# A change to a kernel

A Trainium2 kernel in raw Bass. Each change is traced through the code before it is run; then its result is given, and at the end why.

## The inputs

From the reference program:

~~~python
kernel_name = 'mk_sandwich_d2_jaxref_r8_7d4318'
~~~

The reference program's inputs, by name, type and shape:

~~~text
L0_attn_hidden_states: float32 [4, 256, 512]
L0_attn_W_in: float32 [2048, 512]
L0_attn_conv_w: float32 [1024, 4]
L0_attn_conv_b: float32 [1024]
L0_attn_W_x: float32 [64, 1024]
L0_attn_W_dt: float32 [1024, 32]
L0_attn_b_dt: float32 [1024]
L0_attn_A_log: float32 [1024, 16]
L0_attn_D: float32 [1024]
L0_attn_W_out: float32 [512, 1024]
L0_ffn_gate_w: int32 [1376, 512]
L0_ffn_gate_s: float32 [1376]
L0_ffn_up_w: int32 [1376, 512]
L0_ffn_up_s: float32 [1376]
L0_ffn_down_w: int32 [512, 1376]
L0_ffn_down_s: float32 [512]
L1_attn_Wq: float32 [4096, 512]
L1_attn_Wkr: float32 [512, 512]
L1_attn_Wdk: float32 [512, 512]
L1_attn_Wupk: float32 [512, 512]
L1_attn_Wupv: float32 [1024, 512]
L1_attn_Wo: float32 [512, 4096]
L1_ffn_w1: float32 [1792, 512]
L1_ffn_mean_w1: float32 [1792, 512]
L1_ffn_w2: float32 [512, 1792]
L1_ffn_mean_w2: float32 [512, 1792]
L1_ffn_w3: float32 [1792, 512]
L1_ffn_mean_w3: float32 [1792, 512]
~~~

## The kernel

This version passes the check below. Parts that the changes do not touch are left out, as marked.

~~~python
import numpy as np
import concourse.bass as bass
from concourse import mybir
F32 = mybir.dt.float32
F32R = mybir.dt.float32r
I32 = mybir.dt.int32
ALU = mybir.AluOpType
ACT = mybir.ActivationFunctionType
AX_X = mybir.AxisListType.X
P = 128
BATCH, SEQ, DM = 4, 256, 512
TOK = BATCH * SEQ
TT = TOK // P
KM = DM // P
HALF = 512
D_IN, N_ST, K_CONV, RANK = 1024, 16, 4, 32
KI = D_IN // P
NX = RANK + 2 * N_ST
F0 = 11
F1 = 14
FF0, FF1 = 1376, 1792
HEADS, GROUPS, HD = 32, 8, 128
HPG = HEADS // GROUPS
QT = SEQ // P
ROPE_HALF = 32
RMS_EPS, LN_EPS = 1e-6, 1e-5
N_DIFF = FF1 * DM
DIFF_COLS = N_DIFF // P
NEG = -1.0e30
C_ID, C_COS, C_SIN = 0, P, P + SEQ
C_COSK, C_SINK, C_MASK, C_END = P + 2 * SEQ, P + 3 * SEQ, P + 4 * SEQ, 2 * P + 4 * SEQ
V_CW = 0
V_CB = V_CW + KI * K_CONV
V_BDT = V_CB + KI
V_AL = V_BDT + KI
V_D = V_AL + BATCH * KI * N_ST
V_END = V_D + BATCH * KI
N_SUMS = 8
KB = 1024
class Places:
    def __init__(self, nc, tag, start, end):
        self.nc, self.tag, self.at, self.end = nc, tag, start, end
    def __call__(self, name, shape, dt=F32):
        size = int(np.prod(shape[1:])) * 4
        t = self.nc.alloc_sbuf_tensor_at(f"{self.tag}_{name}", list(shape), dt, offset=self.at)
        self.at += (size + 31) // 32 * 32
        assert self.at <= self.end, (self.tag, name, self.at - self.end)
        return t
class Stretches:
    def __init__(self, nc, *stretches):
        self.places = [Places(nc, f"stretch{i}", a, b) for i, (a, b) in enumerate(stretches)]
    def __call__(self, name, shape, dt=F32):
        size = int(np.prod(shape[1:])) * 4
        for p in self.places:
            if p.at + size <= p.end:
                return p(name, shape, dt)
        raise ValueError(f"no room for {name}")
class Signals:
    def __init__(self, nc):
        self.nc, self.held = nc, []
    def __call__(self, name):
        self.held.append(self.nc.alloc_semaphore(name))
        return self.held[-1]
    def close(self):
        self.nc.clear_and_free_semaphores(self.held)
        self.nc.all_engine_barrier()
def at_least(eng, sem, value):
    if isinstance(value, int) and value <= 0:
        return
    eng.wait_ge(sem, value)
def paired_steps(eng, n, step, head=3, tail=0):
    pairs = (n - max(2, tail) - head) // 2
    for i in range(head):
        step(i, i % 2)
    if pairs > 0:
        with eng.Fori(0, pairs) as j:
            step(j * 2 + head, 1)
            step(j * 2 + head + 1, 0)
    for i in range(head + 2 * max(pairs, 0), n):
        step(i, i % 2)
def exists(i, n):
    return not isinstance(i, int) or 0 <= i < n
def f32(ap):
    return ap.bitcast(F32)
def by_batch(ap):
    return ap.rearrange("p (b t) -> p b t", b=BATCH)
def cols(i, width):
    return bass.ds(i * width, width)
# ... lines 89 to 93 left out
        @block.sync
        def _(sp):
            xv = x_in.rearrange("(t p) c -> p t c", p=P)
            sp.dma_start(M.x[:, 0:1, :], xv[:, 0:1, :]).then_inc(loaded, 16)
            sp.wait_ge(loaded, 32)
        @block.scalar
        def _(act):
            act.dma_start(M.const[:, 0:P], consts[:, 0:P]).then_inc(loaded, 16)
        @block.gpsimd
        def _(pool):
            nc.gpsimd.memset(M.half[:, :], -0.5).then_inc(made, 1)
            nc.gpsimd.memset(M.ones[:, :], 1.0).then_inc(made, 1)
            pool.wait_ge(made, 2)
    signals.close()
def finish_phase(nc, tag, M, place, K, hidden=None, gate=None, w_raw=None, acc=None,
                 out_scale=None, last_out=None, norm_only=False, ahead=(), x_loads=()):
    signals = Signals(nc)
    sem = lambda n: signals(f"{tag}_{n}")
    proj = hidden is not None
    split_w, split_wl = sem("w_hi"), sem("w_lo")
    gated, h_hi, h_lo = sem("hidden_gated"), sem("hidden_hi"), sem("hidden_lo")
    y_ready, scaled = sem("y_ready"), sem("y_scaled")
    y_stats, y_moments, y_var, y_rstd, y_normed = (sem("y_stats"), sem("y_moments"), sem("y_var"),
                                                   sem("y_rstd"), sem("y_normed"))
    x_new, x_stats, x_moments, x_var, x_rstd, xn_ready = (sem("x_new"), sem("x_stats"), sem("x_moments"),
                                                          sem("x_var"), sem("x_rstd"), sem("xn_ready"))
    ahead_in, x_in = sem("ahead_in"), [sem(f"x_in{i}") for i in range(len(x_loads))]
    transposed, x_hi, x_lo, stored = sem("transposed"), sem("x_hi"), sem("x_lo"), sem("stored")
    if proj:
        wh = place("wh", [P, K, DM], F32R)
        wl = place("wl", [P, K, DM], F32R)
        hh = [place(f"hh{i}", [P, K, P], F32R) for i in range(2)]
        hl = [place(f"hl{i}", [P, K, P], F32R) for i in range(2)]
        hg = [place(f"hg{i}", [P, K, P]) for i in range(2)] if gate is not None else None
    small = place("small", [P, 2, 32])
    tmp = place("tmp", [P, DM])
    xn = [place(f"xn{i}", [P, DM]) for i in range(2)]
    ident = M.const[:, C_ID:C_ID + P]
    ps_y = [M.ps[:, i, :] for i in range(2)]
    ps_t = [M.ps[:, 2 + i, :] for i in range(2)]
    store = last_out is not None
    lag = 1 if norm_only else 2
    def y_of(t, s):
        if not proj:
            return acc[:, bass.ds(t, 1), :].rearrange("p a c -> p (a c)")
        return tmp[:, :] if out_scale is not None else ps_y[s]
    def x_of(t):
        return M.x[:, t, :]
    with nc.Block() as block:
        @block.sync
        def _(sp):
            for i, (_, dst, src) in enumerate(x_loads):
                sp.dma_start(dst, src).then_inc(x_in[i], 16)
            for dst, src in ahead:
                sp.dma_start(dst, src).then_inc(ahead_in, 16)
            for t in range(TT if store else 0):
                sp.wait_ge(x_new, t + 1)
                sp.dma_start(last_out[t * P:(t + 1) * P, :], M.x[:, t, :]).then_inc(stored, 16)
            if store:
                sp.wait_ge(stored, 16 * TT)
            if ahead:
                sp.wait_ge(ahead_in, 16 * len(ahead))
        @block.tensor
        def _(pe):
            def transposes(t, s):
                at_least(pe, xn_ready, t + 1)
                at_least(pe, x_lo, t - 1)
                for c in range(KM):
                    mm = nc.tensor.transpose(ps_t[s][:, c * P:(c + 1) * P], xn[s][:, c * P:(c + 1) * P], ident)
                mm.then_inc(transposed, 1)
            def step(t, s):
                if proj and t < TT:
                    at_least(pe, h_hi, t + 1)
                    at_least(pe, h_lo, t + 1)
                    at_least(pe, scaled if out_scale is not None else y_normed, t - 1)
                    for k in range(K):
                        if isinstance(t, int) and t == 0:
                            pe.wait_ge(split_w, k + 1)
                            pe.wait_ge(split_wl, k + 1)
                        nc.tensor.matmul(ps_y[s], hh[s][:, k, :], wh[:, k, :], start=(k == 0), stop=False)
                        nc.tensor.matmul(ps_y[s], hh[s][:, k, :], wl[:, k, :], start=False, stop=False)
                        mm = nc.tensor.matmul(ps_y[s], hl[s][:, k, :], wh[:, k, :], start=False, stop=(k == K - 1))
                    mm.then_inc(y_ready, 1)
                if not store and t >= lag:
                    transposes(t - lag, (t - lag) % 2)
            for t in range(TT + (0 if store else lag)):
                step(t, t % 2)
        @block.scalar
        def _(act):
            def hidden_hi(t, s):
                at_least(act, y_ready, t - 1)
                src = hidden(t, s)
                if gate is not None:
                    at_least(act, gated, t + 1)
                    src = hg[s][:, :, :]
                nc.scalar.activation(hh[s][:, :, :], src, ACT.Copy).then_inc(h_hi, 1)
            def x_high(t, s):
                at_least(act, transposed, t + 1)
                nc.scalar.activation(M.xh[:, :, cols(t, P)], ps_t[s].rearrange("p (c q) -> p c q", c=KM), ACT.Copy).then_inc(x_hi, 1)
            def step(t, s):
                if proj and t + 1 < TT:
                    hidden_hi(t + 1, 1 - s)
                if not store and t > lag:
                    x_high(t - lag - 1, (t - lag - 1) % 2)
            if proj:
                hidden_hi(0, 0)
                for k in range(K):
                    nc.scalar.activation(wh[:, k, :], w_raw[:, k, :], ACT.Copy).then_inc(split_w, 1)
            for t in range(TT + (0 if store else lag + 1)):
                step(t, t % 2)
        @block.gpsimd
        def _(pool):
            def gating(t, s):
                if gate is not None and t < TT:
                    at_least(pool, h_lo, t - 1)
                    nc.gpsimd.tensor_tensor(hg[s][:, :, :], hidden(t, s), gate(t, s),
                                            ALU.mult).then_inc(gated, 1)
            def hidden_low(t, s):
                src = hidden(t, s) if gate is None else hg[s][:, :, :]
                at_least(pool, y_ready, t - 1)
                at_least(pool, h_hi, t + 1)
                nc.gpsimd.tensor_tensor(hl[s][:, :, :], src, f32(hh[s][:, :, :]), ALU.subtract).then_inc(h_lo, 1)
            def rstd(var, done, out, t, s, col):
                at_least(pool, var, t + 1)
                nc.gpsimd.tensor_tensor(small[:, s, out:out + 1], small[:, s, col:col + 1], M.half[:, :],
                                        ALU.pow).then_inc(done, 1)
            to_new = 0 if proj or norm_only else 1
            def step(t, s):
                if not norm_only and t < TT:
                    rstd(y_var, y_rstd, 9, t, s, 8)
                if proj and t + 2 < TT:
                    hidden_low(t + 2, s)
                if not store and 0 <= t - to_new < TT:
                    rstd(x_var, x_rstd, 25, t - to_new, (t - to_new) % 2, 24)
                if proj:
                    gating(t + 3, 1 - s)
            if proj:
                gating(0, 0)
                gating(1, 1)
                hidden_low(0, 0)
                hidden_low(1, 1)
                gating(2, 0)
            for t in range(TT + to_new):
                step(t, t % 2)
        @block.vector
        def _(dve):
            def x_norm(t, s):
                at_least(dve, x_rstd, t + 1)
                at_least(dve, transposed, t - 1)
                nc.vector.tensor_scalar(xn[s][:, :], x_of(t), small[:, s, 22:23], small[:, s, 25:26],
                                        ALU.subtract, ALU.mult).then_inc(xn_ready, 1)
            def x_low(t, s):
                dve.wait_ge(x_hi, t + 1)
                nc.vector.tensor_tensor(M.xl[:, :, cols(t, P)], ps_t[s].rearrange("p (c q) -> p c q", c=KM),
                                        f32(M.xh[:, :, cols(t, P)]), ALU.subtract).then_inc(x_lo, 1)
            def y_moments_of(t, s):
                if proj:
                    at_least(dve, y_ready, t + 1)
                y = y_of(t, s)
                if out_scale is not None:
                    at_least(dve, x_new, t)
                    nc.vector.tensor_tensor(y, ps_y[s], out_scale[:, :], ALU.mult).then_inc(scaled, 1)
                    at_least(dve, scaled, t + 1)
                nc.vector.bn_stats(small[:, s, 0:6], y).then_inc(y_stats, 1)
                at_least(dve, y_stats, t + 1)
                nc.vector.bn_aggr(small[:, s, 6:8], small[:, s, 0:6]).then_inc(y_moments, 1)
                at_least(dve, y_moments, t + 1)
                nc.vector.tensor_scalar(small[:, s, 8:9], small[:, s, 7:8], LN_EPS, None, ALU.add).then_inc(y_var, 1)
            def residual(t, s):
                at_least(dve, y_rstd, t + 1)
                at_least(dve, x_new, t)
                nc.vector.tensor_scalar(tmp[:, :], y_of(t, s), small[:, s, 6:7], small[:, s, 9:10],
                                        ALU.subtract, ALU.mult).then_inc(y_normed, 1)
                at_least(dve, y_normed, t + 1)
                nc.vector.tensor_tensor(x_of(t), x_of(t), tmp[:, :], ALU.add).then_inc(x_new, 1)
            def x_moments_of(t, s):
                if not norm_only:
                    at_least(dve, x_new, t + 1)
                for i, (first, _, _) in enumerate(x_loads):
                    if first == t:
                        dve.wait_ge(x_in[i], 16)
                nc.vector.bn_stats(small[:, s, 16:22], x_of(t)).then_inc(x_stats, 1)
                at_least(dve, x_stats, t + 1)
                at_least(dve, xn_ready, t - 1)
                nc.vector.bn_aggr(small[:, s, 22:24], small[:, s, 16:22]).then_inc(x_moments, 1)
                at_least(dve, x_moments, t + 1)
                nc.vector.tensor_scalar(small[:, s, 24:25], small[:, s, 23:24], LN_EPS, None, ALU.add).then_inc(x_var, 1)
            to_new = 0 if proj or norm_only else 1
            to_norm, to_low = to_new + 1, lag + 1
            def step(t):
                if not norm_only and t < TT:
                    y_moments_of(t, t % 2)
                if not (store or norm_only) and 0 <= t - to_norm < TT:
                    x_norm(t - to_norm, (t - to_norm) % 2)
                if 0 <= t - to_new < TT:
                    if not norm_only:
                        residual(t - to_new, (t - to_new) % 2)
                    if not store:
                        x_moments_of(t - to_new, (t - to_new) % 2)
                if norm_only and 0 <= t - to_norm < TT:
                    x_norm(t - to_norm, (t - to_norm) % 2)
                if not store and 0 <= t - to_low < TT:
                    x_low(t - to_low, (t - to_low) % 2)
            if proj:
                for k in range(K):
                    dve.wait_ge(split_w, k + 1)
                    nc.vector.tensor_tensor(wl[:, k, :], w_raw[:, k, :], f32(wh[:, k, :]), ALU.subtract).then_inc(split_wl, 1)
            for t in range(TT + max(to_norm, to_low)):
                step(t)
    signals.close()
def widen_phase(nc, tag, M, place, F, kind, raw_dram, base_dram=None, hidden=None,
                x_conv=None, gate=None, scales=None, coeff=None, second=None, diff=None, raw=None, base=None, ahead=()):
    signals = Signals(nc)
    sem = lambda n: signals(f"{tag}_{n}")
    raw_in, ahead_in = [sem("raw_in0"), sem("raw_in1")], sem("ahead_in")
    w_diff, w_sign, w_full, w_hi, w_lo = (sem("w_diff"), sem("w_sign"), sem("w_full"),
                                                  sem("w_hi"), sem("w_lo"))
    prod, first_done, second_done = sem("products"), sem("first_done"), sem("second_done")
    tap = sem("tap")
    d_in, d_sub, d_abs = [sem("diff_in0"), sem("diff_in1")], sem("diff_sub"), sem("diff_abs")
    WC = 2 * KM * P
    RC = WC + DM if kind == "diff" else WC
    wh = [place(f"wh{i}", [P, 2, KM, P], F32R) for i in range(2)]
    wl = [place(f"wl{i}", [P, 2, KM, P], F32R) for i in range(2)]
    mid = [place(f"mid{i}", [P, TOK]) for i in range(2 if kind != "diff" else 1)]
    if kind == "diff":
        full = [place(f"full{i}", [P, RC]) for i in range(2)]
    if diff is not None:
        DC = DIFF_COLS // N_SUMS
        dw = [place(f"dw{i}", [P, 3, DC]) for i in range(2)]
        dm = [place(f"dm{i}", [P, 3, DC]) for i in range(2)]
        tail = F - N_SUMS + 1
    else:
        tail = 0
    flat = lambda t: t[:, :, :, :].rearrange("p a k o -> p (a k o)")
    ps = [[M.ps[:, 4 * s + 2 * a:4 * s + 2 * a + 2, :].rearrange("p a c -> p (a c)") for a in range(2)] for s in range(2)]
    with nc.Block() as block:
        @block.sync
        def _(sp):
            def step(f, s):
                at_least(sp, w_full if kind == "diff" else w_lo, f - 1)
                if not (isinstance(f, int) and f < 2):
                    sp.dma_start(raw[s][:, :], raw_dram[:, cols(f, RC)]).then_inc(raw_in[s], 16)
                    if kind == "diff":
                        sp.dma_start(base[s][:, :], base_dram[:, cols(f, RC)]).then_inc(raw_in[s], 16)
                if diff is not None and exists(f, N_SUMS):
                    at_least(sp, d_abs, f * 3 - 3)
                    for a, (w, m) in enumerate(diff["pairs"]):
                        sp.dma_start(dw[s][:, a, :], w[:, cols(f, DC)]).then_inc(d_in[s], 16)
                        sp.dma_start(dm[s][:, a, :], m[:, cols(f, DC)]).then_inc(d_in[s], 16)
            paired_steps(sp, F, step, tail=tail)
            for dst, src in ahead:
                sp.dma_start(dst, src).then_inc(ahead_in, 16)
# ... lines 347 to 351 left out
        def _(pe):
            def step(f, s):
                at_least(pe, w_hi, f + 1)
                at_least(pe, w_lo, f + 1)
                at_least(pe, first_done, f - 1)
                at_least(pe, second_done, f - 1)
                for a in range(2):
                    for k in range(KM):
                        for w, x in ((wh, M.xh), (wh, M.xl), (wl, M.xh)):
                            for h in range(2):
                                mm = nc.tensor.matmul(ps[s][a][:, h * HALF:(h + 1) * HALF], w[s][:, a, k, :],
                                                      x[:, k, h * HALF:(h + 1) * HALF],
                                                      start=(k == 0 and w is wh and x is M.xh),
                                                      stop=(k == KM - 1 and w is wl))
                    mm.then_inc(prod, 1)
            paired_steps(pe, F, step)
        @block.scalar
        def _(act):
            def prepare(f, s):
                if kind == "diff":
                    at_least(act, w_diff, f + 1)
                    nc.scalar.activation(full[s][:, :], full[s][:, :], ACT.Sign).then_inc(w_sign, 1)
                    at_least(act, w_full, f + 1)
                    src = full[s][:, 0:WC]
                else:
                    at_least(act, raw_in[s], (f - s) * 8)
                    src = raw[s][:, 0:WC]
                at_least(act, prod, 2 * (f - 1))
                nc.scalar.activation(flat(wh[s]), src, ACT.Copy).then_inc(w_hi, 1)
            def differences(f, s):
                for a in range(3):
                    at_least(act, d_sub, 3 * f + a + 1)
                    nc.scalar.activation(dw[s][:, a, :], dw[s][:, a, :], ACT.Abs,
                                         accum_out=diff["sums"][:, a, bass.ds(f, 1)]).then_inc(d_abs, 1)
            def step(f, s):
                if exists(f + 1, F):
                    prepare(f + 1, 1 - s)
                if diff is not None and exists(f, N_SUMS):
                    differences(f, s)
                if kind == "ssm":
                    at_least(act, prod, 2 * f + 1)
                    at_least(act, first_done, f - 1)
                    nc.scalar.activation(mid[s][:, :], ps[s][0], ACT.Identity, bias=M.vec[:, bass.ds(f + V_CB, 1)],
                                         scale=M.vec[:, bass.ds(f * K_CONV + V_CW + K_CONV - 1, 1)]).then_inc(tap, 1)
                    at_least(act, prod, 2 * f + 2)
                    nc.scalar.activation(gate[:, :, cols(f, SEQ)], by_batch(ps[s][1]),
                                         ACT.Silu).then_inc(second_done, 1)
                    at_least(act, tap, 4 * f + 4)
                    nc.scalar.activation(x_conv[:, :, cols(f, SEQ)], by_batch(mid[s][:, :]),
                                         ACT.Silu).then_inc(first_done, 1)
                else:
                    m = mid[s % len(mid)]
                    at_least(act, prod, 2 * f + 1)
                    at_least(act, second_done, f - len(mid) + 1)
                    sc = scales[0][:, bass.ds(f, 1)] if kind == "int" else 1.0
                    nc.scalar.activation(m[:, :], ps[s][0], ACT.Silu, scale=sc).then_inc(first_done, 1)
            prepare(0, 0)
            paired_steps(act, F, step, tail=tail)
        @block.gpsimd
        def _(pool):
            def lows(f, s):
                if kind == "diff":
                    at_least(pool, w_full, f + 1)
                at_least(pool, w_hi, f + 1)
                src = full[s][:, 0:WC] if kind == "diff" else raw[s][:, 0:WC]
                nc.gpsimd.tensor_tensor(flat(wl[s]), src, f32(flat(wh[s])), ALU.subtract).then_inc(w_lo, 1)
            def difference(f, s):
                at_least(pool, raw_in[s], (f - s) * 16)
                at_least(pool, w_lo, f - 1)
                nc.gpsimd.tensor_tensor(full[s][:, :], raw[s][:, :], base[s][:, :], ALU.subtract).then_inc(w_diff, 1)
            def step(f, s):
                if kind != "int":
                    lows(f, s)
                if kind == "diff" and exists(f + 2, F):
                    difference(f + 2, s)
                if diff is not None and exists(f, N_SUMS):
                    at_least(pool, d_in[s], (f - s) * 48 + 96)
                    for a in range(3):
                        nc.gpsimd.tensor_tensor(dw[s][:, a, :], dw[s][:, a, :], dm[s][:, a, :], ALU.subtract).then_inc(d_sub, 1)
# ... lines 431 to 436 left out
        def _(dve):
            def int_lows(f, s):
                at_least(dve, w_hi, f + 1)
                nc.vector.tensor_tensor(flat(wl[s]), raw[s][:, :], f32(flat(wh[s])), ALU.subtract).then_inc(w_lo, 1)
            def whole(f, s):
                at_least(dve, w_sign, f + 1)
                for a, lo, hi in ((0, 0, WC // 2), (1, WC // 2, WC), (2, WC, RC)):
                    src = full[s][:, lo:hi]
                    dst = second[0][:, bass.ds(f, 1), :].rearrange("p a c -> p (a c)") if a == 2 else src
                    ins = nc.vector.scalar_tensor_tensor(dst, src, coeff[:, a:a + 1], base[s][:, lo:hi], ALU.mult, ALU.add)
                ins.then_inc(w_full, 1)
            def step(f, s):
                if kind == "int" and exists(f + 1, F):
                    int_lows(f + 1, 1 - s)
                if kind == "diff" and exists(f + 1, F):
                    whole(f + 1, 1 - s)
                if kind == "ssm":
                    m = mid[s][:, :].rearrange("p (b t) -> p b t", b=BATCH)
                    src = ps[s][0].rearrange("p (b t) -> p b t", b=BATCH)
                    for j in range(1, K_CONV):
                        at_least(dve, tap, 4 * f + j)
                        nc.vector.scalar_tensor_tensor(m[:, :, j:SEQ], src[:, :, 0:SEQ - j],
                                                       M.vec[:, bass.ds(f * K_CONV + V_CW + K_CONV - 1 - j, 1)],
                                                       m[:, :, j:SEQ], ALU.mult, ALU.add).then_inc(tap, 1)
                else:
                    at_least(dve, prod, 2 * f + 2)
                    at_least(dve, first_done, f + 1)
                    sc = scales[1][:, bass.ds(f, 1)] if kind == "int" else 1.0
                    nc.vector.scalar_tensor_tensor(hidden[:, bass.ds(f, 1), :].rearrange("p a c -> p (a c)"), ps[s][1],
                                                   sc, mid[s % len(mid)][:, :], ALU.mult, ALU.mult).then_inc(second_done, 1)
            if kind == "diff":
                whole(0, 0)
# ... lines 469 to 474 left out
def ssm_parameters(nc, M, place, x_conv, dt, bc_dram, wx, wdt, block_mean, bm, cm):
    signals = Signals(nc)
    sem = lambda n: signals(f"par_{n}")
# ... lines 478 to 490 left out
    with nc.Block() as block:
        @block.sync
        def _(sp):
            sp.wait_ge(normed, 2)
            for b in range(BATCH):
                sp.dma_start(bc_dram[b, :, :], ssm[RANK:NX, b * SEQ:(b + 1) * SEQ]).then_inc(stored, 16)
            sp.wait_ge(stored, 16 * BATCH)
            sp.dma_start(bm[:, :, :], bc_dram[0:1, 0:N_ST, :].broadcast_to((P, N_ST, SEQ))).then_inc(loaded, 16)
            sp.dma_start(cm[:, :, :], bc_dram[0:1, N_ST:2 * N_ST, :].broadcast_to((P, N_ST, SEQ))).then_inc(loaded, 16)
            sp.wait_ge(loaded, 32)
        @block.tensor
        def _(pe):
            def mean(h):
                pe.wait_ge(squared, h + 1)
                nc.tensor.matmul(ps_m[:, h * HALF:(h + 1) * HALF], block_mean[:, :],
                                 sq[:, h * HALF:(h + 1) * HALF], start=True, stop=True).then_inc(mean_ready, 1)
# ... lines 507 to 525 left out
        def _(act):
# ... lines 527 to 534 left out
            for f in range(KI):
                act.wait_ge(pre, f + 1)
                nc.scalar.activation(log1p[:, f * TOK:(f + 1) * TOK], ps_dt[f % 2], ACT.Abs,
                                     bias=M.vec[:, V_BDT + f:V_BDT + f + 1]).then_inc(magnitude, 1)
                act.wait_ge(magnitude, f + 1)
                nc.scalar.activation(log1p[:, f * TOK:(f + 1) * TOK], log1p[:, f * TOK:(f + 1) * TOK],
                                     ACT.Exp, scale=-1.0).then_inc(exped, 1)
            for f in range(KI):
                act.wait_ge(exped, f + 1)
                nc.scalar.activation(log1p[:, f * TOK:(f + 1) * TOK], log1p[:, f * TOK:(f + 1) * TOK],
                                     ACT.Ln, bias=1.0).then_inc(logged, 1)
        @block.vector
        def _(dve):
            nc.vector.memset(ssm[NX:P, :], 0.0).then_inc(pad_zero, 1)
            dve.wait_ge(a_exp, 1)
            nc.vector.tensor_scalar(M.vec[:, V_AL:V_D], M.vec[:, V_AL:V_D], -1.0, None, ALU.mult).then_inc(a_done, 1)
            for h in range(2):
                half = slice(h * HALF, (h + 1) * HALF)
                dve.wait_ge(mean_ready, h + 1)
                nc.vector.tensor_scalar(sq[:, half], ps_m[:, half], RMS_EPS, None, ALU.add).then_inc(eps_added, 1)
                dve.wait_ge(rooted, h + 1)
                nc.vector.reciprocal(sq[:, half], sq[:, half]).then_inc(inverse, 1)
                dve.wait_ge(inverse, h + 1)
                dve.wait_ge(kept, h + 1)
                nc.vector.tensor_tensor(ssm[0:NX, half], raw[:, half], sq[:, half], ALU.mult).then_inc(normed, 1)
            for f in range(KI):
                dve.wait_ge(magnitude, f + 1)
                bias = M.vec[:, V_BDT + f:V_BDT + f + 1]
                nc.vector.tensor_scalar(dt[:, :, f * SEQ:(f + 1) * SEQ], by_batch(ps_dt[f % 2]), bias, 0.0,
                                        ALU.add, ALU.max).then_inc(positive, 1)
            for f in range(KI):
                dve.wait_ge(logged, f + 1)
                dve.wait_ge(positive, f + 1)
                part = dt[:, :, f * SEQ:(f + 1) * SEQ]
                nc.vector.tensor_tensor(part, part, by_batch(log1p[:, f * TOK:(f + 1) * TOK]), ALU.add).then_inc(dt_done, 1)
    signals.close()
def scan_phase(nc, M, place, x_conv, dt, bc_dram, bm, cm, w_next, w_next_dram):
    signals = Signals(nc)
    sem = lambda n: signals(f"scan_{n}")
    NH, PIECES = N_ST // 2, 8
    NP = N_ST // PIECES
    W = NH * SEQ
    SLOTS = 4
# ... lines 578 to 587 left out
    ps_y = [M.ps[:, i, 0:SEQ] for i in range(2)]
    flat_x = x_conv[:, :, :].rearrange("p b c -> p (b c)")
    flat_dt = dt[:, :, :].rearrange("p b c -> p (b c)")
    def pairs(eng, body):
        body(0, 0)
        with eng.Fori(1, KI // 2) as j:
            body(0, j)
        with eng.Fori(1, BATCH) as b:
            with eng.Fori(0, KI // 2) as j:
                body(b, j)
    with nc.Block() as block:
        @block.sync
        def _(sp):
            def load(b):
                for h in range(2):
                    at_least(sp, inflow_in, b * 2 * KI - 1 + h)
                    sp.dma_start(bm[:, h * NH:(h + 1) * NH, :],
                                 bc_dram[bass.ds(b, 1), h * NH:(h + 1) * NH, :].broadcast_to((P, NH, SEQ))).then_inc(b_in[h], 16)
                for h in range(2):
                    at_least(sp, weighted, b * PIECES * KI - 4 + 4 * h)
                    sp.dma_start(cm[:, h * NH:(h + 1) * NH, :],
                                 bc_dram[bass.ds(b, 1), N_ST + h * NH:N_ST + (h + 1) * NH, :].broadcast_to((P, NH, SEQ))).then_inc(c_in[h], 16)
# ... lines 610 to 614 left out
        def _(pool):
            pool.sem_inc(slots_free, SLOTS)
            def body(b, j):
                for r in range(2):
                    s = b * KI + j * 2 + r
                    at_least(pool, inflow_in, s * 2 - 2)
                    nc.gpsimd.tensor_tensor(u[r][:, :], flat_dt[:, cols(s, SEQ)], flat_x[:, cols(s, SEQ)],
                                            ALU.mult).then_inc(u_ready, 1)
                    pool.wait_ge(u_ready, s + 1)
                    for h in range(2):
                        at_least(pool, b_in[h], b * 16)
                        pool.wait_ge(slots_free, s * 2 + h + 1)
                        nc.gpsimd.tensor_tensor(slot[2 * r + h].rearrange("p (n t) -> p n t", n=NH),
                                                bm[:, h * NH:(h + 1) * NH, :],
                                                u[r][:, :].rearrange("p (a t) -> p a t", a=1).broadcast_to((P, NH, SEQ)),
                                                ALU.mult).then_inc(inflow_in, 1)
            pairs(pool, body)
        @block.scalar
        def _(act):
            act.wait_ge(heads_zero, 2)
            def finish(s, r):
                nc.scalar.activation(flat_x[:, cols(s, SEQ)], ps_y[r], ACT.Copy).then_inc(finished, 1)
            def body(b, j):
                for r in range(2):
                    s = b * KI + j * 2 + r
                    nc.scalar.activation(xd[r][:, :], flat_x[:, cols(s, SEQ)], ACT.Identity,
                                         scale=M.vec[:, bass.ds(s + V_D, 1)]).then_inc(skip_ready, 1)
                    for c in range(PIECES):
                        last = c == 4 and not (isinstance(s, int) and s == 0)
# ... lines 644 to 656 left out
        def _(dve):
            def part(r, c):
                return slot[2 * r + c // 4][:, (c % 4) * NP * SEQ:(c % 4 + 1) * NP * SEQ]
            def weigh(b, s, r, c):
                dve.wait_ge(scanned, s * PIECES + c + 1)
                if c % 4 == 0:
                    at_least(dve, c_in[c // 4], b * 16)
                nc.vector.tensor_tensor(part(r, c), state[c % 4], cm[:, c * NP:(c + 1) * NP, :].rearrange("p n t -> p (n t)"),
                                        ALU.mult).then_inc(weighted, 1)
            def body(b, j):
                for r in range(2):
                    s = b * KI + j * 2 + r
                    for c in range(PIECES):
# ... lines 670 to 672 left out
                        at_least(dve, weighted, s * PIECES + c - 3)
                        nc.vector.tensor_tensor_scan(state[c % 4], decay[c % 2], part(r, c), 0.0, ALU.mult, ALU.add).then_inc(scanned, 1)
                        if c > 0:
                            weigh(b, s, r, c - 1)
# ... lines 677 to 702 left out
def key_value_phase(nc, M, place, spare, raw, K, V, ch, cl, w_kv, w_v, wq_raw, wqh, wql, wq):
    signals = Signals(nc)
    sem = lambda n: signals(f"kv_{n}")
    R = ROPE_HALF
    NF, VC = 3 * KM, GROUPS * HD
    BUFS = 4
# ... lines 709 to 712 left out
    RING = 3
# ... lines 714 to 728 left out
    def weight(it):
        kind, i = items[it]
        if kind == "step":
            return raw[it % RING][:, 0:KM * P], wh[i % RING][:, :], wl[i % RING][:, :]
        return raw[it % RING][:, :], vwh[:, i, :], vwl[:, i, :]
    with nc.Block() as block:
        @block.sync
        def _(sp):
            for it, (kind, i) in enumerate(items):
                if it < RING:
                    continue
                sp.wait_ge(w_lo, it - RING + 1)
                src, dst = (w_kv[:, i * KM * P:(i + 1) * KM * P], raw[it % RING][:, 0:KM * P]) if kind == "step" else (w_v[:, i, :], raw[it % RING][:, :])
                sp.dma_start(dst, src).then_inc(raw_in[it % RING], 16)
            sp.wait_ge(w_lo, len(items))
            sp.wait_ge(prod, NF)
            sp.dma_start(wq_raw[:, :], wq[:, 0:KM * HPG * HD]).then_inc(q_in, 16)
            sp.wait_ge(q_in, 16)
# ... lines 747 to 793 left out
            def high(it):
                kind, i = items[it]
                at_least(act, raw_in[it % RING], it // RING * 16)
                if kind == "step":
                    at_least(act, prod, i - RING + 1)
                src, hi, _ = weight(it)
                nc.scalar.activation(hi, src, ACT.Copy).then_inc(w_hi, 1)
# ... lines 801 to 829 left out
        def _(pool):
            def low(it):
                pool.wait_ge(w_hi, it + 1)
                src, hi, lo = weight(it)
                nc.gpsimd.tensor_tensor(lo, src, f32(hi), ALU.subtract).then_inc(w_lo, 1)
            done = 0
            for f in range(NF):
# ... lines 837 to 839 left out
                if kinds[f] == "rotated":
                    j = (f - KM) // 2
                    pool.wait_ge(turned_done, 4 * j + 4)
                    nc.gpsimd.tensor_tensor(by_batch(turned[j % 2][:, :]), by_batch(turned[j % 2][:, :]), table(C_SINK),
                                            ALU.mult).then_inc(sine_done, 1)
            pool.wait_ge(q_hi, 1)
            nc.gpsimd.tensor_tensor(wql[:, :, :].rearrange("p k o -> p (k o)"), wq_raw[:, :],
                                    f32(wqh[:, :, :].rearrange("p k o -> p (k o)")), ALU.subtract).then_inc(q_lo, 1)
        @block.vector
        def _(dve):
            def add_turned(j):
                dve.wait_ge(cosine_done, j + 1)
                dve.wait_ge(sine_done, j + 1)
                for q in range(4):
                    rows, to = slice(q * R, (q + 1) * R), (q % 2) * 2 * R
                    nc.vector.tensor_tensor(K[to:to + R, 2 * j + q // 2, :], direct[j % 2][rows, :], turned[j % 2][rows, :],
                                            ALU.add).then_inc(rotated, 1)
            nc.vector.tensor_reduce(M.row_sums[:, :], M.diff_sums[:, :, :], AX_X, ALU.add).then_inc(rows, 1)
            dve.wait_ge(total, 1)
            nc.vector.tensor_scalar(M.coeff[:, :], M.ps[:, 7, 0:3], 1.0 / N_DIFF, None, ALU.mult).then_inc(coeff_done, 1)
            for f in range(NF):
                src = ps[f % BUFS]
# ... lines 862 to 864 left out
                elif kinds[f] == "rotated":
                    j = (f - KM) // 2
                    dve.wait_ge(turned_done, 4 * j + 4)
                    at_least(dve, rotated, 4 * (j - 1))
                    nc.vector.tensor_tensor(by_batch(direct[j % 2][:, :]), by_batch(src), table(C_COSK), ALU.mult).then_inc(cosine_done, 1)
                else:
                    j = (f - KM) // 2
# ... lines 872 to 877 left out
def attention_phase(nc, M, place, raw, wqh, wql, K, V, acc, wq, wo):
    signals = Signals(nc)
    sem = lambda n: signals(f"att_{n}")
    U = GROUPS * BATCH
    SCALE = float(HD) ** -0.5
# ... lines 883 to 890 left out
    QC = HPG * HD
# ... lines 892 to 903 left out
    X = [M.ps[:, 5 + i, :] for i in range(3)]
# ... lines 905 to 907 left out
    def groups(eng, body):
        for b in range(BATCH):
            body(0, b)
        with eng.Fori(1, GROUPS - 1) as g:
            for b in range(BATCH):
                body(g, b)
        for b in range(BATCH):
            body(GROUPS - 1, b)
    def more(g, b):
        return not (isinstance(g, int) and g == GROUPS - 1 and b == BATCH - 1)
    def after(g, b):
        return (g, b + 1) if b < BATCH - 1 else (g + 1, 0)
    with nc.Block() as block:
        @block.sync
        def _(sp):
            def load(g):
                if not isinstance(g, int):
                    sp.wait_ge(wo_lo, g)
                    sp.dma_start(raw[:, :], wq[:, cols(g, KM * QC)]).then_inc(raw_in, 16)
                at_least(sp, wq_lo, g)
                sp.dma_start(raw[:, :], wo[:, cols(g, HPG * DM)]).then_inc(raw_in, 16)
            load(0)
            with sp.Fori(1, GROUPS) as g:
                load(g)
# ... lines 932 to 947 left out
            def scores(g, b):
                v = g * BATCH + b
                pe.wait_ge(q_done, v + 1)
                at_least(pe, exped, v)
                keys = K[:, bass.ds(g, 1), :].rearrange("p a t -> p (a t)")
                for h in range(HPG):
                    nc.tensor.matmul(s0[:, h, :], q[:, h, 0:P], keys[:, b * SEQ:b * SEQ + P], start=True, stop=True)
                for h in range(HPG):
                    mm = nc.tensor.matmul(s1[:, h, :], q[:, h, P:SEQ], keys[:, b * SEQ:(b + 1) * SEQ], start=True, stop=True)
                mm.then_inc(scored, 1)
# ... lines 958 to 988 left out
            def body(g, b):
                if more(g, b):
                    queries(*after(g, b))
                if b > 0:
                    output(g, b - 1)
                elif not (isinstance(g, int) and g == 0):
                    output(g - 1, BATCH - 1)
                attend(g, b)
                if more(g, b):
                    scores(*after(g, b))
# ... lines 999 to 1004 left out
            def turn(g, b):
                v = g * BATCH + b
                act.wait_ge(q_prod, v + 1)
                at_least(act, q_done, v)
                nc.scalar.activation(turned[0:64, :], ps_q[64:128, :], ACT.Copy)
                nc.scalar.activation(turned[64:128, :], ps_q[0:64, :], ACT.Copy).then_inc(q_turned, 1)
            def exps(g, b):
                v = g * BATCH + b
                act.wait_ge(neg_max, v + 1)
                at_least(act, flipped, v * 3)
                at_least(act, inverse, v)
                for h in range(HPG):
                    nc.scalar.activation(pa[:, h, :], s0[:, h, :], ACT.Exp, bias=nm[:, h:h + 1], scale=SCALE,
                                         accum_out=sums[:, h:h + 1])
                for h in range(HPG):
                    ins = nc.scalar.activation(pb[:, h, :], s1[:, h, :], ACT.Exp, bias=nm[:, 4 + h:5 + h], scale=SCALE,
                                               accum_out=sums[:, 4 + h:5 + h])
                ins.then_inc(exped, 1)
            def query_weights(g):
                at_least(act, raw_in, g * 32)
                at_least(act, q_prod, g * BATCH)
                nc.scalar.activation(flat(wqh), raw[:, :], ACT.Copy).then_inc(wq_hi, 1)
            def output_weights(g):
                act.wait_ge(raw_in, g * 32 + 16)
                at_least(act, o_prod, g * BATCH * QT)
                nc.scalar.activation(flat(woh), raw[:, :], ACT.Copy).then_inc(wo_hi, 1)
# ... lines 1031 to 1053 left out
        def _(pool):
            def sine(g, b):
                v = g * BATCH + b
                pool.wait_ge(q_turned, v + 1)
                nc.gpsimd.tensor_tensor(heads(turned[:, :]), heads(turned[:, :]), over_heads(C_SIN, SEQ), ALU.mult).then_inc(q_sine, 1)
            def query_weights(g):
                pool.wait_ge(wq_hi, g)
                nc.gpsimd.tensor_tensor(flat(wql), raw[:, :], f32(flat(wqh)), ALU.subtract).then_inc(wq_lo, 1)
            def output_weights(g):
                pool.wait_ge(wo_hi, g + 1)
                nc.gpsimd.tensor_tensor(flat(wol), raw[:, :], f32(flat(woh)), ALU.subtract).then_inc(wo_lo, 1)
            def body(g, b):
                if more(g, b):
                    sine(*after(g, b))
                if b == 2 and not (isinstance(g, int) and g == GROUPS - 1):
                    query_weights(g + 1)
                if b == 0:
                    output_weights(g)
# ... lines 1072 to 1074 left out
        def _(dve):
            def cosine(g, b):
                v = g * BATCH + b
                dve.wait_ge(q_turned, v + 1)
                nc.vector.tensor_tensor(heads(direct[:, :]), heads(ps_q), over_heads(C_COS, SEQ), ALU.mult).then_inc(q_cosine, 1)
            def rotate(g, b):
                v = g * BATCH + b
                dve.wait_ge(q_cosine, v + 1)
                dve.wait_ge(q_sine, v + 1)
                at_least(dve, scored, v)
                nc.vector.tensor_tensor(flat(q), direct[:, :], turned[:, :], ALU.add).then_inc(q_done, 1)
            def maxima(g, b):
                v = g * BATCH + b
                dve.wait_ge(scored, v + 1)
                nc.vector.tensor_tensor(s0, s0, over_heads(C_MASK, P), ALU.add).then_inc(masked, 1)
                nc.vector.tensor_tensor(s1[:, :, P:SEQ], s1[:, :, P:SEQ], over_heads(C_MASK, P), ALU.add).then_inc(masked, 1)
                dve.wait_ge(masked, v * 2 + 2)
                at_least(dve, exped, v)
                nc.vector.tensor_reduce(mx[:, 0:4], s0, AX_X, ALU.max).then_inc(maxed, 1)
                nc.vector.tensor_reduce(mx[:, 4:8], s1, AX_X, ALU.max).then_inc(maxed, 1)
                dve.wait_ge(maxed, v * 2 + 2)
                nc.vector.tensor_scalar(nm[:, :], mx[:, :], -SCALE, None, ALU.mult).then_inc(neg_max, 1)
            def probabilities(g, b):
                v = g * BATCH + b
                dve.wait_ge(exped, v + 1)
                at_least(dve, normed, v)
                nc.vector.reciprocal(inv[:, :], sums[:, :]).then_inc(inverse, 1)
                dve.wait_ge(inverse, v + 1)
                for h in range(HPG):
                    nc.vector.tensor_scalar(pa[:, h, :], pa[:, h, :], inv[:, h:h + 1], None, ALU.mult)
                for h in range(HPG):
                    ins = nc.vector.tensor_scalar(pb[:, h, :], pb[:, h, :], inv[:, 4 + h:5 + h], None, ALU.mult)
                ins.then_inc(normed, 1)
            def accumulate(v, b):
                for t in range(QT):
                    dve.wait_ge(o_prod, v * QT + t + 1)
                    nc.vector.tensor_tensor(acc[:, QT * b + t, :], X[t], acc[:, QT * b + t, :], ALU.add).then_inc(added, 1)
            def body(g, b):
                v = g * BATCH + b
# ... lines 1114 to 1138 left out
def program(nc, D, out, stop_after=None, taps=None):
    M = type("Memory", (), {})()
    M.ps = nc.alloc_psum_tensor("psum", [P, 8, HALF], F32)
# ... lines 1142 to 1177 left out
    RC = (2 * KM * P + DM)
# ... lines 1179 to 1181 left out
    def step_weights(buffers, dram, width):
        return [(b[:, 0:width], dram[:, i * width:(i + 1) * width]) for i, b in enumerate(buffers)]
# ... lines 1184 to 1217 left out
    K, V = att("k", [P, GROUPS, TOK]), att("v", [P, TT, GROUPS * HD])
# ... lines 1219 to 1253 left out
def stationary(w, tiles=None):
    o, i = w.shape
    return w.reshape(o // P, P, i // P, P).transpose(3, 0, 2, 1)
def rows_padded(w, n):
    return np.concatenate([w, np.zeros((n - w.shape[0],) + w.shape[1:], w.dtype)])
def contraction_major(w):
    o, i = w.shape
    return np.ascontiguousarray(w.T.reshape(i // P, P, o).transpose(1, 0, 2))
def lay_out(a):
# ... lines 1263 to 1265 left out
    L = {"x": a["L0_attn_hidden_states"].reshape(TOK, DM), "const": c, "block_mean": m}
# ... lines 1267 to 1293 left out
def kernel(**inputs):
    import concourse.bacc as bacc
    from concourse.bass_utils import run_bass_kernel_spmd
    nc = bacc.Bacc("TRN2", target_bir_lowering=False, num_devices=1)
    arrays = lay_out({n: np.asarray(v) for n, v in inputs.items()})
    D = {n: nc.dram_tensor(f"in_{n}", v.shape, mybir.dt.from_np(v.dtype), kind="ExternalInput").ap() for n, v in arrays.items()}
    D["bc"] = nc.dram_tensor("bc_rows", (BATCH, 2 * N_ST, SEQ), F32).ap()
    out = nc.dram_tensor("out", (TOK, DM), F32, kind="ExternalOutput").ap()
    program(nc, D, out)
    r = run_bass_kernel_spmd(nc, [{f"in_{n}": v for n, v in arrays.items()}], core_ids=[0])
    return r.results[0]["out"].reshape(BATCH, SEQ, DM)
~~~

## The check

Each version is built for the chip and then run in the instruction-level simulator with its race detector on. The run must end, and the outputs must be finite and agree with the reference within bounds. A version can fail by a data race, a semaphore race, a deadlock, NaN or inf, wrong values, a read of memory that it has not written, or a refusal by the build. The simulator fills memory that was never written with NaN and refuses most reads of bytes that still belong to an earlier tile.

## Change 1, to the kernel above

~~~diff
--- before.py
+++ after.py
@@ -115,6 +115,7 @@
     y_ready, scaled = sem("y_ready"), sem("y_scaled")
     y_stats, y_moments, y_var, y_rstd, y_normed = (sem("y_stats"), sem("y_moments"), sem("y_var"),
                                                    sem("y_rstd"), sem("y_normed"))
+    y_shift, x_shift = sem("y_shift"), sem("x_shift")
     x_new, x_stats, x_moments, x_var, x_rstd, xn_ready = (sem("x_new"), sem("x_stats"), sem("x_moments"),
                                                           sem("x_var"), sem("x_rstd"), sem("xn_ready"))
     ahead_in, x_in = sem("ahead_in"), [sem(f"x_in{i}") for i in range(len(x_loads))]
@@ -136,7 +137,7 @@
     def y_of(t, s):
         if not proj:
             return acc[:, bass.ds(t, 1), :].rearrange("p a c -> p (a c)")
-        return tmp[:, :] if out_scale is not None else ps_y[s]
+        return ps_y[s]
     def x_of(t):
         return M.x[:, t, :]
     with nc.Block() as block:
@@ -165,7 +166,7 @@
                 if proj and t < TT:
                     at_least(pe, h_hi, t + 1)
                     at_least(pe, h_lo, t + 1)
-                    at_least(pe, scaled if out_scale is not None else y_normed, t - 1)
+                    at_least(pe, x_new, t - 1)
                     for k in range(K):
                         if isinstance(t, int) and t == 0:
                             pe.wait_ge(split_w, k + 1)
@@ -190,11 +191,24 @@
             def x_high(t, s):
                 at_least(act, transposed, t + 1)
                 nc.scalar.activation(M.xh[:, :, cols(t, P)], ps_t[s].rearrange("p (c q) -> p c q", c=KM), ACT.Copy).then_inc(x_hi, 1)
+            def y_norm(t, s):
+                act.wait_ge(y_shift, t + 1)
+                nc.scalar.activation(ps_y[s], ps_y[s], ACT.Identity, scale=small[:, s, 9:10],
+                                     bias=small[:, s, 10:11]).then_inc(y_normed, 1)
+            def x_norm(t, s):
+                act.wait_ge(x_shift, t + 1)
+                at_least(act, transposed, t - 1)
+                nc.scalar.activation(xn[s][:, :], x_of(t), ACT.Identity, scale=small[:, s, 25:26],
+                                     bias=small[:, s, 26:27]).then_inc(xn_ready, 1)
             def step(t, s):
                 if proj and t + 1 < TT:
                     hidden_hi(t + 1, 1 - s)
                 if not store and t > lag:
                     x_high(t - lag - 1, (t - lag - 1) % 2)
+                if proj and not store and 0 <= t - 1 < TT:
+                    x_norm(t - 1, 1 - s)
+                if proj and t < TT:
+                    y_norm(t, s)
             if proj:
                 hidden_hi(0, 0)
                 for k in range(K):
@@ -251,7 +265,6 @@
                     at_least(dve, y_ready, t + 1)
                 y = y_of(t, s)
                 if out_scale is not None:
-                    at_least(dve, x_new, t)
                     nc.vector.tensor_tensor(y, ps_y[s], out_scale[:, :], ALU.mult).then_inc(scaled, 1)
                     at_least(dve, scaled, t + 1)
                 nc.vector.bn_stats(small[:, s, 0:6], y).then_inc(y_stats, 1)
@@ -259,6 +272,19 @@
                 nc.vector.bn_aggr(small[:, s, 6:8], small[:, s, 0:6]).then_inc(y_moments, 1)
                 at_least(dve, y_moments, t + 1)
                 nc.vector.tensor_scalar(small[:, s, 8:9], small[:, s, 7:8], LN_EPS, None, ALU.add).then_inc(y_var, 1)
+            def y_shift_of(t, s):
+                at_least(dve, y_rstd, t + 1)
+                at_least(dve, y_normed, t - 1)
+                nc.vector.tensor_scalar(small[:, s, 10:11], small[:, s, 6:7], -1.0, small[:, s, 9:10],
+                                        ALU.mult, ALU.mult).then_inc(y_shift, 1)
+            def x_shift_of(t, s):
+                at_least(dve, x_rstd, t + 1)
+                at_least(dve, xn_ready, t - 1)
+                nc.vector.tensor_scalar(small[:, s, 26:27], small[:, s, 22:23], -1.0, small[:, s, 25:26],
+                                        ALU.mult, ALU.mult).then_inc(x_shift, 1)
+            def add_y(t, s):
+                at_least(dve, y_normed, t + 1)
+                nc.vector.tensor_tensor(x_of(t), ps_y[s], x_of(t), ALU.add).then_inc(x_new, 1)
             def residual(t, s):
                 at_least(dve, y_rstd, t + 1)
                 at_least(dve, x_new, t)
@@ -280,6 +306,18 @@
                 nc.vector.tensor_scalar(small[:, s, 24:25], small[:, s, 23:24], LN_EPS, None, ALU.add).then_inc(x_var, 1)
             to_new = 0 if proj or norm_only else 1
             to_norm, to_low = to_new + 1, lag + 1
+            def step_proj(t):
+                if t < TT:
+                    y_moments_of(t, t % 2)
+                if not store and 0 <= t - to_low < TT:
+                    x_low(t - to_low, (t - to_low) % 2)
+                if not store and 0 <= t - 1 < TT:
+                    x_shift_of(t - 1, (t - 1) % 2)
+                if t < TT:
+                    y_shift_of(t, t % 2)
+                    add_y(t, t % 2)
+                    if not store:
+                        x_moments_of(t, t % 2)
             def step(t):
                 if not norm_only and t < TT:
                     y_moments_of(t, t % 2)
@@ -299,7 +337,10 @@
                     dve.wait_ge(split_w, k + 1)
                     nc.vector.tensor_tensor(wl[:, k, :], w_raw[:, k, :], f32(wh[:, k, :]), ALU.subtract).then_inc(split_wl, 1)
             for t in range(TT + max(to_norm, to_low)):
-                step(t)
+                if proj:
+                    step_proj(t)
+                else:
+                    step(t)
     signals.close()
 def widen_phase(nc, tag, M, place, F, kind, raw_dram, base_dram=None, hidden=None,
                 x_conv=None, gate=None, scales=None, coeff=None, second=None, diff=None, raw=None, base=None, ahead=()):
~~~

### Trace

1. Hunks in order.
 - New semaphores `y_shift`, `x_shift` in `finish_phase`.
 - `y_of` with `proj` always returns `ps_y[s]` (bank 0 or 1), never `tmp`.
 - PE's matmul gate becomes `x_new >= t-1`, replacing `scaled`/`y_normed`.
 - ScalarE gains `y_norm` (in place on `ps_y[s]`, operands `small` 9 and 10) and `x_norm` (`M.x` to `xn[s]`, operands `small` 25 and 26), with calls in `step`.
 - VectorE loses the `x_new >= t` wait before the `out_scale` multiply.
 - VectorE gains `y_shift_of` (column 10), `x_shift_of` (column 26) and `add_y` (bank `s` into `M.x`).
 - A new `step_proj` gives VectorE's order; the last hunk selects it for `proj`.

2. Legality of operands. `small` is `[P, 2, 32]`, so columns 10 and 26 exist and overlap none of 0:6, 6:8, 8, 9, 16:22, 22:24, 24, 25. `y_norm` reads and writes PSUM in fp32 on ScalarE; the Trainium skill's PSUM page allows 4-byte writes from that engine. Its scale and bias are `[P, 1]` SBUF operands, which ACTIVATE accepts. `add_y` has one PSUM tensor input and one SBUF input, within the limit of one PSUM input for VectorE. The scaling multiply also has one of each. The shift ops mix an immediate with one pointer scalar. No operand is illegal. Two more semaphores on some two dozen, freed by `signals.close()`, stay within the 256 on the core, of which some are reserved.

3. Arithmetic. Column 10 becomes `mean * -1 * rstd`; ACTIVATE computes `y*rstd - mean*rstd`, equal to `(y-mean)*rstd`. Column 26 does the same for x. With `out_scale`, `ps_y[s]` is scaled in place before `bn_stats`, so statistics and `y_norm` both see the scaled values. `wait scaled >= t+1` separates the write from `bn_stats`. Values agree up to rounding.

4. Is the bank `ps_y[s]` ever touched by two engines at once? For t=0:
 - PE ends with `y_ready=1`.
 - VectorE scales and takes statistics.
 - Pool's `rstd` sets `y_rstd=1`.
 - `y_shift_of(0)` sets `y_shift=1`.
 - ScalarE `y_norm(0)` sets `y_normed=1`.
 - `add_y(0)` sets `x_new=1`.

 For t=1 the bank is 1. PE at t=2 returns to bank 0 and waits `x_new >= 1`, which is `add_y(0)` complete. At t=7 it waits `x_new >= 6`, which is `add_y(5)`, the last reader of bank 1. The chain closes it, and `start=True` makes the engine-written values irrelevant to the next group.

5. Does the removed `x_new >= t` wait leave something open? It protected `tmp` from the previous residual's read. The `proj` path no longer writes or reads `tmp`; the multiply's destination is bank `s`, guarded by step 4. Closed.

6. Reuse of `small` two tiles later.
 - Column 9: Pool's y `rstd(2)` waits `y_var >= 3`, issued after `add_y(1)` and so after `y_normed >= 2`. `y_norm(0)` is finished, and it had waited for `y_shift_of(0)`, the other reader.
 - Columns 6:8: `bn_aggr(2)` also follows `add_y(0)`, hence `y_shift_of(0)`.
 - Column 10: `y_shift_of(2)` waits `y_normed >= 1`, which covers `y_norm(0)`.
 - Column 26: `x_shift_of(2)` waits `xn_ready >= 1`.
 - Columns 22:24: `bn_aggr(2)` in `x_moments_of` waits `xn_ready >= 1`; `x_norm(0)` waited `x_shift >= 1`, so column 22 has been read.
 - Column 25: Pool's x `rstd(2)` waits `x_var >= 3`, after that same wait.

 No overwrite is unordered.

7. Same-engine reads after writes on VectorE need waits, as the skill's VectorE page warns. `y_shift_of` reads column 6 after `y_moments >= t+1` and column 9 after `y_rstd >= t+1`. `x_shift_of` reads 22 after `x_moments >= t+1` from the previous step and 25 after `x_rstd`. `x_moments_of` waits `x_new >= t+1` before reading the row that `add_y` wrote. All present.

8. `xn[s]` and `M.x`. `x_norm(t)` on ScalarE waits `transposed >= t-1`, so PE has read tile t-2 from the same buffer. `M.x[:, t]` is complete because `x_shift` follows `x_rstd`, `x_var` and `x_new`. PE's `transposes(t)` waits `xn_ready >= t+1`. In `proj` only ScalarE increments `y_normed` and `xn_ready`; outside it only VectorE does. No counter has two sources.

9. Could the new ScalarE order deadlock? Middle trip, t=4:
 - ScalarE: `hidden_hi(5)` needs `y_ready >= 4`; `x_high(1)` needs `transposed >= 2`, supplied in PE step 3; `x_norm(3)` needs `x_shift >= 4` and `transposed >= 2`; `y_norm(4)` needs `y_shift >= 5`.
 - VectorE: `y_moments_of(4)` needs `y_ready >= 5`; `x_low(1)` needs `x_hi >= 2`; `x_shift_of(3)` needs `x_rstd >= 4`; then `y_shift_of(4)`, `add_y(4)`, and `x_moments_of(4)` needing `xn_ready >= 3`, from ScalarE step 3.
 - Pool step 3 does `hidden_low(5)` before x `rstd(3)`, needing `h_hi >= 6`. That is `hidden_hi(5)`, first in ScalarE step 4, before `x_norm(3)`. It needs `y_norm(3)`, just ahead of it on ScalarE, whose `y_rstd(3)` Pool issues first in step 3.
 - PE step 4 needs `h_hi >= 5` and `h_lo >= 5` (ScalarE step 3, Pool step 2), `x_new >= 3`, then `transposes(2)` needing `xn_ready >= 3` from ScalarE step 3 and `x_lo >= 1` from VectorE step 3.

 Every dependence points backward. Gating also fits: `gating(6)` in Pool step 3 needs `h_lo >= 5`, already issued.

10. Ends. At t=0 `x_norm(-1)` and `x_shift_of(-1)` are excluded by range tests. ScalarE and VectorE run 11 steps, PE 10, Pool 8. `x_shift_of(7)` and `x_norm(7)` fall in step 8, `transposes(7)` in PE step 9, `x_high(7)` and `x_low(7)` in step 10. With `store`, ScalarE runs 8 steps, all eight `y_norm` calls included; x work is skipped everywhere, and the output DMA waits `x_new >= t+1`.

11. Transpose banks 2 and 3: `x_high(t)` follows `transposed >= t+1`, `x_low(t)` follows `x_hi >= t+1`, and PE returns to the bank after `x_lo >= t-1`. Moving `x_low` earlier in the step leaves these waits. The non-`proj` phases still call `step`, with `tmp` and VectorE's `x_norm` intact.

12. The left-out body of `program` chooses arguments only; nothing in the printed change depends on it. The riskiest new access is ScalarE's in-place write of `ps_y[s]`, closed by `y_shift >= t+1` before it, `y_normed >= t+1` in `add_y` after it, and `x_new >= t-1` on PE. No fault was found, so the version is expected to pass.

Verdict before the run: it passes the check (chance of passing: 92 in 100).

### Result

The version passed the check. It also gave the right result on a Trainium2 chip.

## Why change 1 passed

A near version deadlocked:

~~~text
DeadlockException: Deadlock detected!
simulate(): machine quiescent with 10 timeline(s) still parked — deadlock:
  Core 0: ACT waits for DVE, DVE waits for ACT.
  The program has branches, so an instruction said to be still to come may never run.
  Core 0: ACT is stuck at I-3224 (EventSemaphore, just before kernel.py:201): fa_x_shift (Sem113) is 2 and must be >= 3. DVE I-3428 (TensorScalarPtr, kernel.py:283) would add 1, but comes 2 instructions after I-3425, where DVE is stuck; 5 more instructions would add to it.
[cut]
~~~

From that version to this one:

~~~diff
--- before.py
+++ after.py
@@ -204,10 +204,10 @@
                 if proj and t + 1 < TT:
                     hidden_hi(t + 1, 1 - s)
+                if not store and t > lag:
+                    x_high(t - lag - 1, (t - lag - 1) % 2)
                 if proj and not store and 0 <= t - 1 < TT:
                     x_norm(t - 1, 1 - s)
                 if proj and t < TT:
                     y_norm(t, s)
-                if not store and t > lag:
-                    x_high(t - lag - 1, (t - lag - 1) % 2)
             if proj:
                 hidden_hi(0, 0)
~~~

The easiest break was the order of `x_high` and `x_norm` on ScalarE. At step 3 of the `proj` path (`lag` 2, `to_low` 3), VectorE's `step_proj` runs `x_low(0)`, which has `dve.wait_ge(x_hi, t + 1)`, before `x_shift_of(2)`. ScalarE's `x_norm(2)` waits `x_shift` >= 3. The passing version issues `x_high(0)` before `x_norm(2)`. It needs only `transposed` >= 1, from PE step 2, so `x_hi` reaches 1, `x_low(0)` runs and `x_shift_of(2)` follows.

The near version put `x_high` last in the step, behind `x_norm` and `y_norm`. ScalarE then waited for the third `x_shift` while `x_high(0)` stood behind that wait. The message fits: `fa_x_shift` is 2 and must be >= 3, and the increment I-3428 comes 2 instructions after I-3425, where VectorE is stuck. The message does not name I-3425's semaphore; it is likely the `x_hi` wait of `x_low(0)`. Steps 1 and 2 call no `x_high` or `x_low`, which is why two increments succeeded.

The rule comes from the code and the message: each engine runs its stream in order, so a producer placed behind a wait must not be what that wait's supplier needs.

The trace in hindsight. The forecast was right. Step 9 decided it: it sets `x_high(1)` before `x_norm(3)` and `x_low(1)` before `x_shift_of(3)`, the order that matters. It never said that this order is what prevents a cycle, and step 12 ranked the in-place `ps_y[s]` write as riskiest instead.

Step 9 is false in "Every dependence points backward": by its own account Pool step 3's `hidden_low(5)` needs `h_hi` >= 6, supplied by ScalarE step 4. That edge points forward in step number but closes no cycle.

Step 12 guessed at left-out lines with "chooses arguments only".

The result settles the deadlock doubt, and the chip run gave the right result.

To carry over. When work moves between engines in a software pipeline, pair the orders within one step: if VectorE does `x_low` before `x_shift_of`, ScalarE must issue `x_high` before the `x_norm` that waits for that shift.
